# A change to a kernel

A Trainium2 kernel in raw Bass. Each change is traced through the code before it is run; then its result is given, and at the end why.

## The inputs

From the reference program:

~~~python
kernel_name = 'mk_audio_tower_d1_tok_audfeat512_r4_8d91f5'
~~~

The reference program's inputs, by name, type and shape:

~~~text
x: float32 [64, 196, 96]
L0_tok_kv_w: float32 [1152, 96]
L0_tok_kv_g: float32 [1152]
L0_tok_kv_b: float32 [1152]
L0_tok_kv_m: float32 [1152]
L0_tok_kv_v: float32 [1152]
L0_tok_q_w: float32 [384, 96]
L0_tok_q_g: float32 [384]
L0_tok_q_b: float32 [384]
L0_tok_q_m: float32 [384]
L0_tok_q_v: float32 [384]
L0_tok_proj_w: float32 [128, 768]
L0_tok_proj_g: float32 [128]
L0_tok_proj_b: float32 [128]
L0_tok_proj_m: float32 [128]
L0_tok_proj_v: float32 [128]
L0_tok_attention_biases: float32 [12, 196]
L0_tok_bias_idxs: int32 [49, 196]
L0_attn_W_Q: float32 [128, 128]
L0_attn_W_K: float32 [128, 128]
L0_attn_W_V: float32 [128, 128]
L0_attn_W_G: float32 [128, 128]
L0_attn_W_O: float32 [128, 128]
L0_attn_gn_weight: float32 [128]
L0_attn_gn_bias: float32 [128]
L0_ffn_gate_w: float32 [128, 16]
L0_ffn_w1: float32 [16, 128, 512]
L0_ffn_b1: float32 [16, 512]
L0_ffn_w2: float32 [16, 512, 128]
L0_ffn_b2: float32 [16, 128]
L0_ffn_sw1: float32 [128, 512]
L0_ffn_sb1: float32 [512]
L0_ffn_sw2: float32 [512, 128]
L0_ffn_sb2: float32 [128]
~~~

## The kernel

This version passes the check below. Parts that the changes do not touch are left out, as marked.

~~~python
import math
from contextlib import ExitStack
import numpy as np
import concourse.bass as bass
from concourse import mybir
F32 = mybir.dt.float32
BF16 = mybir.dt.bfloat16
I32 = mybir.dt.int32
ALU = mybir.AluOpType
ACT = mybir.ActivationFunctionType
AX = mybir.AxisListType
ds = bass.ds
# ... lines 13 to 27 left out
T = B * NQ
# ... lines 29 to 31 left out
NG = NP // TG
GT = TG * T2
E = 16
HID = 512
HC = HID // 128
CAP = T // E
TH = CAP // 2
EC = 8
ROW = D + E
SA, SB_ = -(-CAP // 16), 16
# ... lines 42 to 46 left out
def build(nc, d, out):
    with ExitStack() as ctx:
        tok_scope = ExitStack()
        scope = [ctx]
        def sb(name, shape, dt=F32):
            return scope[0].enter_context(nc.sbuf_tensor(name, shape, dt))
        def sem(name):
            return ctx.enter_context(nc.semaphore(name))
        bank = [ctx.enter_context(nc.psum_tensor(f"bank{k}", [128, 512], F32)) for k in range(8)]
# ... lines 56 to 68 left out
        same_expert = sb("same_expert", [128, 128])
        before = sb("before", [128, 128])
# ... lines 71 to 90 left out
        idx_f = sb("idx_f", [HALF, 2, 7 * N], I32)
# ... lines 92 to 101 left out
        neg_max = sb("neg_max", [CR, 2, CH])
        p_t = sb("p_t", [HALF, 2, ROWS])
        px_t = sb("px_t", [CA, H, T2])
        o_rec = sb("o_rec", [T2, 2, H // 2])
        o_sb = sb("o_sb", [T2, DH])
        o_u = sb("o_u", [T2, DH])
        o_a = sb("o_a", [T2, DH])
        three = sb("three", [T2, 1])
        a_t = sb("a_t", [128, DH // 128, T2])
        tok_scope.close()
        scope[0] = ctx
        hn_t = sb("hn_t", [D, T])
        hn_g = [sb(f"hn_g{p}", [D, GT]) for p in range(2)]
        rows = sb("rows", [T2, NP, ROW])
        logit = sb("logit", [T2, NP, E])
        lmax, lsum = sb("lmax", [T2, NP]), sb("lsum", [T2, NP])
        stats = sb("stats", [T2, TG, 6])
        mean_var = sb("mean_var", [T2, TG, 2])
        rstd = sb("rstd", [T2, TG])
        ln = sb("ln", [T2, TG, D])
        stats2 = sb("stats2", [T2, TG, 6])
        mean_var2 = sb("mean_var2", [T2, TG, 2])
        mean_all, rstd_all = sb("mean_all", [T2, NP]), sb("rstd_all", [T2, NP])
        hn = [sb(f"hn{p}", [T2, TG, D]) for p in range(2)]
        ret_scope = ExitStack()
        scope[0] = ret_scope
        ln_t = sb("ln_t", [D, GT])
        k_t = sb("k_t", [D, GT])
        v_sb = sb("v_sb", [T2, TG, D])
        gate_all = sb("gate_all", [T2, NP, D])
        q_heads = [sb(f"q_heads{p}", [D, RH, T2]) for p in range(2)]
        sc_tmp = sb("sc_tmp", [T2, RH // 2, T2])
        sc = [sb(f"sc{p}", [T2, RH, T2]) for p in range(2)]
        ret = sb("ret", [T2, TG * RH, RD])
        ret_c = sb("ret_c", [T2, TG * RH, RD])
        ret_sq = sb("ret_sq", [T2, TG * RH, RD])
        ret_n = sb("ret_n", [T2, TG, D])
        gmean = sb("gmean", [T2, TG * RH])
        gstd = sb("gstd", [T2, TG * RH])
        z = [sb(f"z{p}", [T2, TG, D]) for p in range(2)]
        z_t = [sb(f"z_t{p}", [D, GT]) for p in range(2)]
        ret_scope.close()
# ... lines 144 to 151 stand in the diff
        out_g = [sb(f"out_g{p}", [T2, TG, D]) for p in range(2)]
        slot = sb("slot", [T2, TG, 128], I32)
        slot_a, slot_b = sb("slot_a", [T2, TG, 128], I32), sb("slot_b", [T2, TG, 128], I32)
        hot_a = sb("hot_a", [T2, TG, EC, E, SA], BF16)
        hot_at = sb("hot_at", [T2, TG, EC, E, SA], BF16)
        hot_ap = sb("hot_ap", [T2, TG, EC, E, SA], BF16)
        hot_b = sb("hot_b", [T2, TG, EC, E, SB_], BF16)
        list_t = sb("list_t", [EG * SA, 2, EG, SB_])
        list_s = sb("list_s", [EG * SA, 2, SB_])
        list_r = sb("list_r", [2 * E, TH])
        idx_all = sb("idx_all", [TH, 2 * E], I32)
        idx2 = [sb(f"idx2{p}", [TH, 2], I32) for p in range(RING)]
        tok = [[sb(f"tok{p}{s}", [TH, ROW]) for s in range(2)] for p in range(RING)]
        tok_t = [sb(f"tok_t{p}", [D, CAP]) for p in range(2)]
        w1 = [sb(f"w1{p}", [D, HID]) for p in range(RING)]
        w2 = [sb(f"w2{p}", [128, HC, D]) for p in range(RING)]
        b1 = [sb(f"b1{p}", [128, HC]) for p in range(RING)]
        b2 = [sb(f"b2{p}", [TH, D]) for p in range(RING)]
        ehid = [sb(f"ehid{p}", [128, HC, CAP]) for p in range(2)]
        y = [[sb(f"y{p}{s}", [TH, D]) for s in range(2)] for p in range(RING)]
        small_in, wts2_in = sem("small_in"), sem("wts2_in")
        names = ("step ln_step gn_step stat_step var_ready std_ready ln_ready lt_ready lt_copied q_ready k_ready k_copied vg_ready vg_copied qm_made "
                 "sa_ready sb_ready sb_copied sa_done sb_done pv_ready ret_copied c_ready sq_ready gvar_ready gstd_ready gn_ready "
                 "pool_step z_done zs_ready zt_ready zt_copied wo_ready h2_done stats_done l_var l_std hn_ready hnt_ready hnt_copied hng_copied "
                 "rows_copied lg_ready lg_done lx_ready le_ready pr_ready xp_ready xp_copied sh_ready sh_gelu shy_ready shy_taken "
                 "cnt_ready tot_ready col_ready off_ready slot_ready slot_taken hot_ready list_ready list_done lr_ready lr_done "
                 "table_out list_out list_in idx_copied tt_ready tt_copied eh_ready eh_gelu ey_ready ey_taken y_done "
                 "scattered").split()
        (step, ln_step, gn_step, stat_step, var_ready, std_ready, ln_ready, lt_ready, lt_copied, q_ready, k_ready, k_copied, vg_ready, vg_copied, qm_made,
         sa_ready, sb_ready, sb_copied, sa_done, sb_done, pv_ready, ret_copied, c_ready, sq_ready, gvar_ready, gstd_ready, gn_ready,
         pool_step, z_done, zs_ready, zt_ready, zt_copied, wo_ready, h2_done, stats_done, l_var, l_std, hn_ready, hnt_ready, hnt_copied, hng_copied,
         rows_copied, lg_ready, lg_done, lx_ready, le_ready, pr_ready, xp_ready, xp_copied, sh_ready, sh_gelu, shy_ready, shy_taken,
         cnt_ready, tot_ready, col_ready, off_ready, slot_ready, slot_taken, hot_ready, list_ready, list_done, lr_ready, lr_done,
         table_out, list_out, list_in, idx_copied, tt_ready, tt_copied, eh_ready, eh_gelu, ey_ready, ey_taken, y_done,
         scattered) = (sem(n) for n in names)
        out_sent = [sem(f"out_sent{p}") for p in range(2)]
        tok_in = [sem(f"tok_in{p}") for p in range(RING)]
        ew_in = [sem(f"ew_in{p}") for p in range(RING)]
        out_rows = out.rearrange("(i p) c -> p i c", p=T2)
        const_in = sem("const_in")
        wts_in = sem("wts_in")
        idx_in = [sem(f"idx_in{p}") for p in range(2)]
# ... lines 194 to 219 left out
        with nc.Block() as block:
            @block.sync
            def _(sp):
# ... lines 223 to 253 left out
                for o, n in ((w_q, "w_q"), (w_k, "w_k"), (w_vg, "w_vg"), (w_o, "w_o"), (head_mask, "head_mask"), (decay, "decay"),
                             (gate_w, "gate_w"), (sw1, "sw1"), (sw2, "sw2"), (sb1, "sb1"), (same_expert, "same_expert"),
                             (before, "before"), (iota_slot, "iota_slot"), (tok_col, "tok_col"), (tile_num, "tile_num"), (diag, "diag")):
# ... lines 257 to 289 left out
            def _(pool):
# ... lines 291 to 298 left out
                def decay_b(g, u, first=False):
# ... lines 300 to 303 left out
                    nc.gpsimd.tensor_tensor(sc[u % 2][:, RH // 2:RH, :], sc_tmp[:], decay[:, RH // 2:RH, :], ALU.mult).then_inc(sb_done, 1)
                def squares(g):
                    pool.wait_ge(c_ready, g + 1)
                    nc.gpsimd.tensor_tensor(ret_sq[:], ret_c[:], ret_c[:], ALU.mult).then_inc(sq_ready, 1)
                def gate_input(g):
                    pool.wait_ge(gn_ready, g + 1)
                    nc.gpsimd.tensor_tensor(ret_n[:], ret_n[:], gn_w[:].unsqueeze(1).to_broadcast([T2, TG, D]), ALU.mult).then_inc(pool_step, 1)
                    pool.wait_ge(pool_step, 2 * g + 1)
                    nc.gpsimd.tensor_tensor(ret_n[:], ret_n[:], gn_b[:].unsqueeze(1).to_broadcast([T2, TG, D]), ALU.add).then_inc(pool_step, 1)
                    pool.wait_ge(pool_step, 2 * g + 2)
                    zg = gate_all[:, ds(TG * g, TG), :]
                    nc.gpsimd.tensor_tensor(zg, ret_n[:], zg, ALU.add).then_inc(z_done, 1)
# ... lines 316 to 347 left out
                def scatter(e, p):
                    pool.wait_ge(y_done, 2 * e + 2)
                    pool.sem_inc(pool_waited, 1)
                    for s in range(2):
                        nc.gpsimd.indirect_dma_start(out=out, out_offset=bass.IndirectOffsetOnAxis(ap=idx2[p][:, s:s + 1], axis=0),
                                                     in_=y[p][s][:], in_offset=None, compute_op=ALU.add).then_inc(scattered, 16)
# ... lines 354 to 367 left out
            def _(act):
# ... lines 369 to 522 left out
                def copy_tt(e, p):
                    act.wait_ge(tt_ready, e + 1)
                    nc.scalar.copy(tok_t[p][:], bank[0][:, 0:CAP]).then_inc(tt_copied, 1)
                def gelu_expert(e, p):
                    for c in range(HC):
                        act.wait_ge(eh_ready, 2 * e + c // 2 + 1)
                        nc.scalar.activation(ehid[p % 2][:, c, :], bank[1 + c // 2][:, (c % 2) * CAP:(c % 2 + 1) * CAP], ACT.Gelu_apprx_tanh,
# ... lines 530 to 540 left out
            def _(dve):
# ... lines 542 to 569 left out
                for n, (s, par) in enumerate(((s_qk, par_qk), (s_v, par_v))):
                    dve.wait_ge(set_act, n + 1)
                    dve.wait_ge(set_dve, setup(nc.vector.reciprocal(s[:, 0, :], s[:, 0, :])))
                    dve.wait_ge(set_dve, setup(nc.vector.tensor_tensor(s[:, 0, :], s[:, 0, :], par[:, 0, :], ALU.mult)))
                    dve.wait_ge(set_dve, setup(nc.vector.tensor_tensor(s[:, 1, :], s[:, 0, :], par[:, 2, :], ALU.mult)))
                    dve.wait_ge(set_dve, setup(nc.vector.tensor_tensor(s[:, 1, :], par[:, 1, :], s[:, 1, :], ALU.subtract)))
                    hot(3 + n)
                for o, w, n in ((q_aug, q_w, 0), (k_aug, k_w, H)):
                    setup(nc.vector.tensor_tensor(o[:, :, 0:C], w[:], s_qk[:, 0, n:n + H].unsqueeze(2).to_broadcast([KD, H, C]), ALU.mult))
                    setup(nc.vector.tensor_copy(o[:, :, C], s_qk[:, 1, n:n + H]))
                dve.wait_ge(set_dve, done[0])
                setup(nc.vector.tensor_scalar(q_aug[:], q_aug[:], -(KD ** -0.5), None, ALU.mult))
                hot(5)
                setup(nc.vector.tensor_tensor(v_aug[0:C, :, 0:VD], v_w[:].rearrange("c (h e) -> c h e", h=H),
                                              s_v[0:C, 0, 0:DH].rearrange("c (h e) -> c h e", h=H), ALU.mult))
# ... lines 585 to 587 left out
                setup(nc.vector.tensor_tensor(proj[:], proj[:], s_v[:, 0, DH:DH + D].unsqueeze(1).to_broadcast([128, DH // 128, D]), ALU.mult))
                dve.wait_ge(set_dve, done[0])
                setup(nc.vector.tensor_scalar(proj[:], proj[:], 1.0 / 6.0, None, ALU.mult))
# ... lines 591 to 596 left out
                def add_bias(k, kp, first=False, chunks=range(CH)):
                    if not first and 0 in chunks:
                        dve.wait_ge(t_ready, 3 * k - 3)
                    for c in chunks:
                        m = chunk_rows(c)
                        if c % 2 == 0:
                            dve.wait_ge(s_ready, 3 * k + c // 2 + 1)
                            dve.sem_inc(dve_waited, 1)
                        ins = nc.vector.tensor_tensor_reduce(
                            out=probs[0:m, kp, c, :], in0=s_bank[c // 2][0:m, (c % 2) * N:(c % 2 + 1) * N],
                            in1=bias_neg[0:m, c, :], scale=1.0, scalar=3.0e38, op0=ALU.add, op1=ALU.min,
                            accum_out=neg_max[0:m, kp, c:c + 1])
                        ins.then_inc(ttr_done, 1)
                def copy_pt(k, kk, t):
                    if True:
                        w = chunk_cols(t)
                        dve.wait_ge(t_ready, 3 * k + t + 1)
                        nc.vector.tensor_copy(p_t[:, :, 2 * CR * t:2 * CR * t + w],
                                              t_bank[(3 * kk + t) % 2][0:HALF, 0:4 * CR].rearrange("p (s r) -> p s r", s=2)[:, :, 0:w]).then_inc(pt_copied, 1)
                def copy_g(i, g):
                    if True:
                        dve.wait_ge(g_ready, 3 * i + g + 1)
                        nc.vector.tensor_copy(g_t[:, :, 4 * g * NQ:4 * (g + 1) * NQ].rearrange("p b (h q) -> p h b q", h=4),
                                              m_bank[g][0:CA, 0:4 * T2].rearrange("p (h b q) -> p h b q", h=4, b=2)).then_inc(g_copied, 1)
                def take_o(i, first=False):
                    for a in range(2):
                        o = m_bank[a][0:T2, 0:6 * (VD + 1)].rearrange("p (h e) -> p h e", h=6)
                        dve.wait_ge(o_ready, 2 * i + a + 1)
                        nc.vector.reciprocal(o_rec[:, a, :], o[:, :, VD]).then_inc(o_rec_done, 1)
                        dve.wait_ge(o_rec_done, 2 * i + a + 1)
                        if a == 0 and not first:
                            dve.wait_ge(a_ready, i)
                        nc.vector.tensor_tensor(o_sb[:, a * 6 * VD:(a + 1) * 6 * VD].rearrange("p (h e) -> p h e", h=6),
                                                o[:, :, 0:VD], o_rec[:, a, :].unsqueeze(2).to_broadcast([T2, 6, VD]), ALU.mult).then_inc(o_read, 1)
                def take_h(i):
                    dve.wait_ge(h_ready, i + 1)
                    nc.vector.tensor_tensor(row_of_h(i), m_bank[2][0:T2, 0:D], s_v[0:T2, 1, DH:DH + D], ALU.add).then_inc(h_copied, 1)
                def hard_swish(i, first=False):
                    dve.wait_ge(u_ready, i + 1)
                    if not first:
                        dve.wait_ge(at_ready, 2 * i)
                    nc.vector.scalar_tensor_tensor(out=o_a[:], in0=o_u[:], scalar=6.0, in1=o_sb[:], op0=ALU.min, op1=ALU.mult).then_inc(a_ready, 1)
                def body(i, first=False, second=False, last=False):
                    add_bias(2 * i + 1, 1, first=first)
                    copy_pt(2 * i, 0, 0)
# ... lines 642 to 650 stand in the diff
                    if not last:
                        add_bias(2 * i + 2, 0, chunks=range(0, 2))
                    copy_pt(2 * i + 1, 1, 2)
                    if not last:
                        add_bias(2 * i + 2, 0, chunks=range(2, CH))
                    if not first:
                        hard_swish(i - 1, first=second)
                    take_o(i, first=first)
                    if not first:
                        take_h(i - 1)
                for g in range(3):
                    copy_g(0, g)
                dve.wait_ge(bias_back, 96)
                for part in range(2):
                    nc.vector.tensor_tensor(bias_neg[:, 0:CH - 1], bias_neg[:, 0:CH - 1], bias_low[:, part, 0:CH - 1], ALU.add).then_inc(parts_done, 1)
                    m = chunk_rows(CH - 1)
                    nc.vector.tensor_tensor(bias_neg[0:m, CH - 1], bias_neg[0:m, CH - 1], bias_low[0:m, part, CH - 1], ALU.add).then_inc(parts_done, 1)
                    dve.wait_ge(parts_done, 6 + 2 * (part + 1))
                add_bias(0, 0, first=True)
                body(0, first=True)
                body(1, second=True)
                with dve.Fori(2, NP - 1) as i:
                    body(i)
                body(NP - 1, last=True)
                hard_swish(NP - 1)
                take_h(NP - 1)
                dve.wait_ge(wts2_in, WTS2)
                LN1 = 2 * TG + 1
                GN1 = 4
                def moments(g):
                    for u in range(TG):
                        nc.vector.bn_stats(stats[:, u, :], h_all[:, ds(TG * g + u, 1), :].rearrange("p a c -> p (a c)")).then_inc(ln_step, 1)
                    dve.wait_ge(ln_step, LN1 * g + TG)
                    dve.sem_inc(dve_waited, 1)
                    for u in range(TG):
                        nc.vector.bn_aggr(mean_var[:, u, :], stats[:, u, :]).then_inc(ln_step, 1)
                    dve.wait_ge(ln_step, LN1 * g + 2 * TG)
                    nc.vector.tensor_scalar_add(rstd[:], mean_var[:, :, 1], EPS).then_inc(var_ready, 1)
                def normalise(g, first=False):
                    dve.wait_ge(std_ready, g + 1)
                    nc.vector.reciprocal(rstd[:], rstd[:]).then_inc(ln_step, 1)
                    dve.wait_ge(ln_step, LN1 * g + LN1)
                    if not first:
                        dve.wait_ge(lt_ready, g)
                    for u in range(TG):
                        ins = nc.vector.tensor_scalar(ln[:, u, :], h_all[:, ds(TG * g + u, 1), :].rearrange("p a c -> p (a c)"),
                                                      mean_var[:, u, 0:1], rstd[:, u:u + 1], ALU.subtract, ALU.mult)
                    ins.then_inc(ln_ready, 1)
                def group_norm_a(g):
                    dve.wait_ge(ret_copied, g + 1)
                    nc.vector.tensor_reduce(gmean[:], ret[:], AX.X, ALU.add).then_inc(gn_step, 1)
                    dve.wait_ge(gn_step, GN1 * g + 1)
                    nc.vector.tensor_scalar(gmean[:], gmean[:], 1.0 / RD, None, ALU.mult).then_inc(gn_step, 1)
                    dve.wait_ge(gn_step, GN1 * g + 2)
                    nc.vector.tensor_tensor(ret_c[:], ret[:], gmean[:].unsqueeze(2).to_broadcast([T2, TG * RH, RD]), ALU.subtract).then_inc(c_ready, 1)
                def group_norm_b(g):
                    dve.wait_ge(sq_ready, g + 1)
                    nc.vector.tensor_reduce(gstd[:], ret_sq[:], AX.X, ALU.add).then_inc(gn_step, 1)
                    dve.wait_ge(gn_step, GN1 * g + 3)
                    nc.vector.tensor_scalar(gstd[:], gstd[:], 1.0 / RD, EPS, ALU.mult, ALU.add).then_inc(gvar_ready, 1)
                def group_norm_c(g, first=False):
# ... lines 712 to 716 left out
                    nc.vector.tensor_tensor(ret_n[:].rearrange("p u (h r) -> p (u h) r", h=RH), ret_c[:],
                                            gstd[:].unsqueeze(2).to_broadcast([T2, TG * RH, RD]), ALU.mult).then_inc(gn_ready, 1)
                def spread_q(g, u, first=False):
# ... lines 720 to 724 left out
                    nc.vector.tensor_tensor(q_heads[u % 2][:], bank[1][:, u * T2:(u + 1) * T2].unsqueeze(1).to_broadcast([D, RH, T2]),
                                            head_mask[:].unsqueeze(2).to_broadcast([D, RH, T2]), ALU.mult).then_inc(qm_made, 1)
                def decay_a(g, u, first=False):
# ... lines 728 to 731 left out
                    nc.vector.tensor_tensor(sc[u % 2][:, 0:RH // 2, :], bank[5][0:T2, 0:GT].rearrange("p (h t) -> p h t", h=TG),
                                            decay[:, 0:RH // 2, :], ALU.mult).then_inc(sa_done, 1)
# ... lines 734 to 765 left out
                def residual(g, p):
                    dve.wait_ge(wo_ready, g + 1)
                    hg = h_all[:, ds(TG * g, TG), :]
                    nc.vector.tensor_tensor(hg, bank[1 + 2 * p][0:T2, :].rearrange("p (u c) -> p u c", u=TG), hg, ALU.add).then_inc(h2_done, 1)
# ... lines 770 to 780 left out
                    nc.vector.tensor_scalar_add(rstd_all[:, ds(TG * g, TG)], mean_var2[:, :, 1], EPS).then_inc(stats_done, 1)
                residual(0, 0)
                residual(1, 1)
                moments2(0)
                with dve.Fori(1, NG // 2) as j:
                    for p in range(2):
                        residual(2 * j + p, p)
                        moments2(2 * j + p - 1)
                moments2(NG - 1)
                dve.wait_ge(stats_done, NG)
                dve.sem_inc(l_var, 1)
                dve.wait_ge(l_std, 1)
                nc.vector.reciprocal(rstd_all[:], rstd_all[:]).then_inc(stats_done, 1)
                dve.wait_ge(stats_done, NG + 1)
                def second_norm(g, p, first=False):
                    if not first:
                        dve.wait_ge(rows_copied, g - 1)
                        dve.wait_ge(hnt_ready, g - 1)
                    for u in range(TG):
                        ins = nc.vector.tensor_scalar(hn[p][:, u, :], h_all[:, ds(TG * g + u, 1), :].rearrange("p a c -> p (a c)"),
                                                      mean_all[:, ds(TG * g + u, 1)], rstd_all[:, ds(TG * g + u, 1)], ALU.subtract, ALU.mult)
                    ins.then_inc(hn_ready, 1)
                second_norm(0, 0, True)
                second_norm(1, 1, True)
                with dve.Fori(1, NG // 2) as j:
                    for p in range(2):
                        second_norm(2 * j + p, p)
                n_steps = 0
                m = [n_steps]
                def then(ins):
                    m[0] += 1
                    ins.then_inc(step, 1)
                    dve.wait_ge(step, m[0])
                dve.wait_ge(lg_done, NG)
                then(nc.vector.tensor_reduce(lmax[:], logit[:], AX.X, ALU.max))
                nc.vector.tensor_tensor(logit[:], logit[:], lmax[:].unsqueeze(2).to_broadcast([T2, NP, E]), ALU.subtract).then_inc(lx_ready, 1)
                dve.wait_ge(le_ready, 1)
                then(nc.vector.tensor_reduce(lsum[:], logit[:], AX.X, ALU.add))
                then(nc.vector.reciprocal(lsum[:], lsum[:]))
                dve.wait_ge(rows_copied, NG)
                nc.vector.tensor_tensor(rows[:, :, D:ROW], logit[:], lsum[:].unsqueeze(2).to_broadcast([T2, NP, E]), ALU.mult).then_inc(pr_ready, 1)
                dve.wait_ge(pr_ready, 1)
# ... lines 823 to 860 stand in the diff
                then(nc.vector.tensor_tensor_scan(scan_e[:], equal[:], equal[:], 0.0, ALU.add, ALU.bypass))
                nc.vector.tensor_copy(col[:, 1:2], scan_e[:, GT - 1:GT]).then_inc(col_ready, 1)
                dve.wait_ge(off_ready, 1)
                then(nc.vector.tensor_scalar(col[:, 2:3], bank[6][:, 8:9], -1.0, float(CAP), ALU.mult, ALU.add))
                then(nc.vector.tensor_tensor(col[:, 2:3], col[:, 2:3], bank[6][:, 16:17], ALU.subtract))
                then(nc.vector.scalar_tensor_tensor(out=sel[:], in0=scan_e[:], scalar=col[:, 2:3], in1=equal[:], op0=ALU.is_le, op1=ALU.mult))
                then(nc.vector.tensor_tensor(sel[:], sel[:], above[:], ALU.add))
                then(nc.vector.tensor_tensor_scan(scan_s[:], sel[:], sel[:], 0.0, ALU.add, ALU.bypass))
                nc.vector.tensor_copy(col[:, 3:4], scan_s[:, GT - 1:GT]).then_inc(col_ready, 1)
                dve.wait_ge(off_ready, 2)
                then(nc.vector.tensor_scalar(col[:, 2:3], bank[6][:, 24:25], -256.0, None, ALU.add))
                nc.vector.scalar_tensor_tensor(out=scan_e[:], in0=scan_s[:], scalar=col[:, 2:3], in1=sel[:], op0=ALU.add, op1=ALU.mult).then_inc(slot_ready, 1)
                dve.wait_ge(slot_taken, 1)
                then(nc.vector.tensor_scalar(slot[:], bank[4][0:T2, :].rearrange("p (j m) -> p j m", j=TG), 255.0, None, ALU.add))
                nc.vector.tensor_scalar(slot_a[:], slot[:], 4, None, ALU.logical_shift_right)
                then(nc.vector.tensor_scalar(slot_b[:], slot[:], SB_ - 1, None, ALU.bitwise_and))
                for j in range(TG):
                    for o, a, w in ((hot_a, slot_a, SA), (hot_b, slot_b, SB_)):
                        nc.vector.tensor_tensor(o[:, j], a[:, j, :].rearrange("p (e c) -> p c e", e=E).unsqueeze(3).to_broadcast([T2, EC, E, w]),
                                                iota_slot[:, 0:w].unsqueeze(1).unsqueeze(1).to_broadcast([T2, EC, E, w]), ALU.is_equal).then_inc(step, 1)
                m[0] += 2 * TG
                dve.wait_ge(step, m[0])
                for j in range(TG):
                    flat = hot_a[:, j].rearrange("p c e a -> p c (e a)")
                    nc.vector.tensor_scalar(hot_ap[:, j].rearrange("p c e a -> p c (e a)"), flat, tok_col[:, 0:1], None, ALU.mult)
                    nc.vector.tensor_tensor(hot_at[:, j].rearrange("p c e a -> p c (e a)"), flat,
                                            tile_num[:, j, :].unsqueeze(2).to_broadcast([T2, EC, E * SA]), ALU.mult).then_inc(hot_ready, 1)
                dve.wait_ge(list_ready, 1)
                lb = bank[5][0:EG * SA, :].rearrange("p (g k m) -> p g k m", g=2, k=2)
                lt = list_t[:].rearrange("p g e b -> p g (e b)")
                then(nc.vector.tensor_scalar(lt, lb[:, :, 1, :], float(T2), None, ALU.mult))
                then(nc.vector.tensor_tensor(lt, lb[:, :, 0, :], lt, ALU.add))
                then(nc.vector.tensor_tensor(list_t[:], list_t[:], diag[:].unsqueeze(1).to_broadcast([EG * SA, 2, EG, SB_]), ALU.mult))
                nc.vector.tensor_reduce(list_s[:], list_t[:].rearrange("p g e b -> p g b e"), AX.X, ALU.add).then_inc(list_done, 1)
                dve.wait_ge(lr_ready, 1)
                nc.vector.tensor_copy(idx_all[:], bank[6][0:TH, 0:2 * E]).then_inc(lr_done, 1)
                def take_y(e, p, first=False):
                    dve.wait_ge(ey_ready, e + 1)
                    dve.wait_ge(ew_in[p], 64 * (e // RING + 1) if isinstance(e, int) else 16 * (e - p) + 64)
                    if not first:
                        dve.wait_ge(scattered, 32 * (e - RING + 1))
                    for s in range(2):
                        nc.vector.tensor_tensor(y[p][s][:], bank[3][0:TH, s * D:(s + 1) * D], b2[p][:], ALU.add).then_inc(ey_taken, 1)
                    for s in range(2):
                        dve.wait_ge(ey_taken, 2 * e + s + 1)
                        nc.vector.tensor_scalar(y[p][s][:], y[p][s][:], tok[p][s][:, ds(D + e, 1)], None, ALU.mult).then_inc(y_done, 1)
# ... lines 907 to 912 left out
            def _(pe):
# ... lines 914 to 928 left out
                def g_product(i, g, p, first=False):
                    if g == 0:
                        pe.wait_ge(x_in[p], 32 * (i // 2 + 1) if isinstance(i, int) else 16 * (i - p) + 32)
                    if first:
                        pe.wait_ge(mat_copied, 3)
                    elif isinstance(i, int) and i == 1:
                        pe.wait_ge(g_copied, g + 1)
                    elif g < 2:
                        pe.wait_ge(o_read, 2 * i - 3 + g)
                    elif not (isinstance(i, int) and i == 2):
                        pe.wait_ge(h_copied, i - 2)
                    xs = x_t[p][:, :].rearrange("c (b y x) -> c b y x", b=2, y=RES)[:, :, ::STRIDE, ::STRIDE]
                    for h in range(4):
                        ins = nc.tensor.matmul(m_bank[g][0:CA, h * T2:(h + 1) * T2].rearrange("c (b y x) -> c b y x", b=2, y=7),
                                               qk_mat[:, 4 * g + h, :], xs, start=True, stop=True)
                    ins.then_inc(g_ready, 1)
# ... lines 945 to 952 left out
                            ins.then_inc(s_ready, 1)
                def turn_probs(k, kp, f0, first=False, groups=range(3)):
                    for t in groups:
                        pe.wait_ge(exp_done, CH * k + min(2 * t + 2, CH))
                        if not (first and t < 2):
                            pe.wait_ge(pt_copied, 3 * k + t - 1)
                        for c in range(2 * t, min(2 * t + 2, CH)):
                            m = chunk_rows(c)
                            for s in range(2):
                                o = s * 2 * CR + (c - 2 * t) * CR
                                ins = nc.tensor.transpose(t_bank[(f0 + t) % 2][0:HALF, o:o + m], probs[0:m, kp, c, s * HALF:(s + 1) * HALF], ident[0:m, 0:m])
                        ins.then_inc(t_ready, 1)
                def px_product(k, b, p, banks, waits):
                    for a in range(2):
                        pe.wait_ge(pt_copied, 3 * k + 2 + a)
                        waits(a)
                        for s in range(2):
                            ins = nc.tensor.matmul(m_bank[banks[a]][0:CA, 0:6 * NQ], x_n[p][:, 2 * b + s, :], p_t[:, s, a * 6 * NQ:(a + 1) * 6 * NQ],
                                                   start=(s == 0), stop=(s == 1))
                        ins.then_inc(px_ready, 1)
                def turn_a(i, a):
                    if a == 0:
                        pe.wait_ge(a_ready, i + 1)
                    for c in range(3):
                        ins = nc.tensor.transpose(m_bank[1 + a][:, c * T2:(c + 1) * T2], o_a[:, (3 * a + c) * 128:(3 * a + c + 1) * 128], ident[0:T2, 0:T2])
                    ins.then_inc(at_ready, 1)
                def project(i):
                    pe.wait_ge(at_copied, 2 * i + 2)
                    for c in range(DH // 128):
                        ins = nc.tensor.matmul(m_bank[2][0:T2, 0:D], a_t[:, c, :], proj[:, c, :], start=(c == 0), stop=(c == DH // 128 - 1))
                    ins.then_inc(h_ready, 1)
                def o_product(i, a, first):
                    pe.wait_ge(px_copied, 4 * i + 3 + a)
                    if a == 1 and not first:
                        pe.wait_ge(at_copied, 2 * i - 1)
                    for h in range(6):
                        ins = nc.tensor.matmul(m_bank[a][0:T2, h * (VD + 1):(h + 1) * (VD + 1)], px_t[:, 6 * a + h, :], v_aug[:, 6 * a + h, :],
                                               start=True, stop=True)
                    ins.then_inc(o_ready, 1)
                def body(i, p, first=False, last=False):
                    s_product(2 * i + 1, 1, p)
# ... lines 994 to 1002 stand in the diff
                            pe.wait_ge(g_copied, 3 * (i + 1) + 1 + a)
                        else:
                            pe.wait_ge(o_read, 2 * i - 1 + a)
                    px_product(2 * i, 0, p, (0, 1), before_px0)
                    turn_probs(2 * i + 1, 1, 3, groups=range(0, 2))
                    if not last:
                        pe.wait_ge(g_copied, 3 * (i + 1) + 3)
                        s_product(2 * i + 2, 0, 1 - p, chunks=range(0, 2))
                    turn_probs(2 * i + 1, 1, 3, groups=range(2, 3))
                    if not last:
                        s_product(2 * i + 2, 0, 1 - p, chunks=range(2, CH))
                    def before_px1(a):
                        if a == 0:
                            pe.wait_ge(px_copied, 4 * i + 1)
                        elif last:
                            pe.wait_ge(h_copied, i - 1)
                    px_product(2 * i + 1, 1, p, (0, 2), before_px1)
                    if not first:
                        pe.wait_ge(px_copied, 4 * i + 2)
                        turn_a(i - 1, 0)
                    o_product(i, 0, first)
                    if not first:
                        pe.wait_ge(px_copied, 4 * i + 4)
                        turn_a(i - 1, 1)
                    o_product(i, 1, first)
                    if not first:
                        project(i - 1)
                pe.wait_ge(ones_set, 4)
                for g in range(3):
                    g_product(0, g, 0, first=True)
                pe.wait_ge(g_copied, 3)
                pe.wait_ge(bank_read, 28)
                s_product(0, 0, 0, first=True)
                body(0, 0, first=True)
                body(1, 1)
                with pe.Fori(1, NP // 2 - 1) as j:
                    body(2 * j, 0)
                    body(2 * j + 1, 1)
                body(NP - 2, 0)
                body(NP - 1, 1, last=True)
                pe.wait_ge(o_read, 2 * NP)
# ... lines 1044 to 1066 left out
                def scores(g, u, first=False):
# ... lines 1068 to 1071 left out
                    for a, (taken, ready) in enumerate(((sa_done, sa_ready), (sb_copied, sb_ready))):
# ... lines 1073 to 1125 left out
                out_projection(0, 0, first=True)
                turn_z(2, 0)
                out_projection(1, 1, first=True)
                with pe.Fori(1, NG // 2 - 1) as j:
                    for p in range(2):
                        turn_z(2 * j + p + 1, 1 - p)
                        out_projection(2 * j + p, p)
                turn_z(NG - 1, 1)
                out_projection(NG - 2, 0)
                out_projection(NG - 1, 1)
                def turn_hn(g, p, first=False):
                    pe.wait_ge(hn_ready, g + 1)
                    if not first:
                        pe.wait_ge(hnt_copied, g - 1)
                    for u in range(TG):
                        ins = nc.tensor.transpose(bank[2 * p][:, u * T2:(u + 1) * T2], hn[p][:, u, :], ident[0:T2, 0:T2])
                    ins.then_inc(hnt_ready, 1)
                def gate(g, p, first=False):
                    pe.wait_ge(hng_copied, g + 1)
                    if first:
                        pe.wait_ge(h2_done, NG)
                    else:
                        pe.wait_ge(lg_done, g - 1)
                    for u in range(TG):
                        ins = nc.tensor.matmul(bank[1 + 2 * p][0:T2, u * E:(u + 1) * E], hn_g[p][:, u * T2:(u + 1) * T2], gate_w[:], start=True, stop=True)
                    ins.then_inc(lg_ready, 1)
                turn_hn(0, 0, first=True)
                turn_hn(1, 1, first=True)
                gate(0, 0, first=True)
                turn_hn(2, 0)
                gate(1, 1, first=True)
                with pe.Fori(1, NG // 2 - 1) as j:
                    for p in range(2):
                        turn_hn(2 * j + p + 1, 1 - p)
                        gate(2 * j + p, p)
                turn_hn(NG - 1, 1)
                gate(NG - 2, 0)
                gate(NG - 1, 1)
                pe.wait_ge(pr_ready, 2)
                for j in range(TG):
                    ins = nc.tensor.transpose(bank[4][:, j * T2:(j + 1) * T2],
                                              prob_j[:, j, :], ident[0:T2, 0:T2])
# ... lines 1168 to 1181 stand in the diff
                    for u in range(TG):
# ... lines 1183 to 1192 stand in the diff
                with pe.Fori(1, NG // 2) as j:
                    for p in range(2):
                        shared(2 * j + p, p)
                pe.wait_ge(col_ready, 1)
                nc.tensor.matmul(bank[6][:, 8:9], same_expert[:], col[:, 0:1], start=True, stop=True)
                nc.tensor.matmul(bank[6][:, 16:17], before[:], col[:, 1:2], start=True, stop=True).then_inc(off_ready, 1)
                pe.wait_ge(col_ready, 2)
                nc.tensor.matmul(bank[6][:, 24:25], before[:], col[:, 3:4], start=True, stop=True).then_inc(off_ready, 1)
                pe.wait_ge(slot_ready, 1)
                for j in range(TG):
                    ins = nc.tensor.transpose(bank[4][0:T2, j * 128:(j + 1) * 128], scan_e[:, j * T2:(j + 1) * T2], ident[:])
                ins.then_inc(slot_taken, 1)
                pe.wait_ge(hot_ready, TG)
                pe.wait_ge(shy_taken, NG)
                for g in range(2):
                    for k, hot in enumerate((hot_ap, hot_at)):
                        for j in range(TG):
                            for c in range(EC):
                                ins = nc.tensor.matmul(bank[5][0:EG * SA, (2 * g + k) * 128:(2 * g + k + 1) * 128],
                                                       hot[:, j, c, g * EG:(g + 1) * EG, :].rearrange("p e a -> p (e a)"),
                                                       hot_b[:, j, c, g * EG:(g + 1) * EG, :].rearrange("p e b -> p (e b)"),
                                                       start=(j == 0 and c == 0), stop=(j == TG - 1 and c == EC - 1))
                ins.then_inc(list_ready, 1)
                pe.wait_ge(list_in, 32)
                nc.tensor.transpose(bank[6][0:TH, 0:2 * E], list_r[:], ident[0:2 * E, 0:2 * E]).then_inc(lr_ready, 1)
                def turn_tok(e, p):
                    pe.wait_ge(tok_in[p], 32 * (e // RING + 1) if isinstance(e, int) else (32 // RING) * (e - p) + 32)
                    for s in range(2):
                        ins = nc.tensor.transpose(bank[0][:, s * TH:(s + 1) * TH], tok[p][s][:, 0:D], ident[0:TH, 0:TH])
                    ins.then_inc(tt_ready, 1)
                def hidden(e, p, first=False):
                    pe.wait_ge(ew_in[p], 64 * (e // RING + 1) if isinstance(e, int) else 16 * (e - p) + 64)
                    pe.wait_ge(tt_copied, e + 1)
                    for c in range(HC):
                        if not first and c % 2 == 0:
                            pe.wait_ge(eh_gelu, HC * (e - 1) + c + 2)
                        ins = nc.tensor.matmul(bank[1 + c // 2][:, (c % 2) * CAP:(c % 2 + 1) * CAP], w1[p][:, c * 128:(c + 1) * 128], tok_t[p % 2][:],
                                               start=True, stop=True)
                        if c % 2:
                            ins.then_inc(eh_ready, 1)
                def output(e, p, first=False):
# ... lines 1234 to 1263 left out
def constants():
# ... lines 1265 to 1272 left out
    return {
        "decay": decay.astype(f),
        "head_mask": (np.arange(D)[:, None] // RD == np.arange(RH)[None, :]).astype(f),
        "same_expert": same.astype(f),
# ... lines 1277 to 1323 left out
~~~

## The check

Each version is built for the chip and then run in the instruction-level simulator with its race detector on. The run must end, and the outputs must be finite and agree with the reference within bounds. A version can fail by a data race, a semaphore race, a deadlock, NaN or inf, wrong values, a read of memory that it has not written, or a refusal by the build. The simulator fills memory that was never written with NaN and refuses most reads of bytes that still belong to an earlier tile.

## Change 1, to the kernel above

~~~diff
--- before.py
+++ after.py
@@ -144,8 +144,10 @@
         scope[0] = ctx
         prob_j = sb("prob_j", [T2, TG, E * EC])
         xp = sb("xp", [128, GT])
-        thr, cand, bit, mask = (sb(n, [128, 1], I32) for n in ("thr", "cand", "bit", "mask"))
-        cnt = sb("cnt", [128, 1])
+        thr = sb("thr", [128, 1], I32)
+        digit = sb("digit", [128, 2, 3], I32)
+        cand, mask, flip = (sb(n, [128, 3], I32) for n in ("cand", "mask", "flip"))
+        cnt = sb("cnt", [128, 3])
         above, equal, scan_e, sel, scan_s = (sb(n, [128, GT]) for n in ("above", "equal", "scan_e", "sel", "scan_s"))
         col = sb("col", [128, 4])
         hid = [sb(f"hid{p}", [128, HC, GT]) for p in range(2)]
@@ -642,9 +644,9 @@
                     copy_pt(2 * i, 0, 1)
                     if not last:
                         copy_g(i + 1, 0)
+                        copy_g(i + 1, 1)
                     copy_pt(2 * i, 0, 2)
                     if not last:
-                        copy_g(i + 1, 1)
                         copy_g(i + 1, 2)
                     for t in range(2):
                         copy_pt(2 * i + 1, 1, t)
@@ -823,38 +825,45 @@
                 nc.vector.tensor_copy(prob_j[:].rearrange("p j (e c) -> p c j e", e=E),
                                       rows[:, :, D:ROW].rearrange("p (c j) e -> p c j e", j=TG)).then_inc(pr_ready, 1)
                 nc.vector.memset(thr[:], 0)
-                nc.vector.memset(bit[:], 1 << 30)
+                for k in range(1, 4):
+                    nc.vector.memset(digit[:, 0, k - 1:k], k << 29)
+                    nc.vector.memset(digit[:, 1, k - 1:k], (k ^ (k - 1)) << 29)
                 dve.wait_ge(xp_ready, 1)
                 then(nc.vector.tensor_copy(xp[:], bank[4][:, 0:GT]))
                 then(nc.vector.tensor_tensor(h_all[:], h_all[:], sb2[:].unsqueeze(1).to_broadcast([T2, NP, D]), ALU.add))
                 n_steps = m[0]
-                SEARCH = 5
+                SEARCH = 7
                 def search(q, base):
-                    nc.vector.tensor_tensor(cand[:], thr[:], bit[:], ALU.bitwise_or).then_inc(step, 1)
+                    nc.vector.tensor_tensor(cand[:], thr[:].to_broadcast([128, 3]), digit[:, 0, :], ALU.bitwise_or).then_inc(step, 1)
                     dve.wait_ge(step, base + 1)
-                    nc.vector.tensor_scalar(above[:], xp[:], cand[:].bitcast(F32), None, ALU.is_ge, ALU.add, accum_out=cnt[:]).then_inc(cnt_ready, 1)
+                    for k in range(3):
+                        ins = nc.vector.tensor_scalar(above[:], xp[:], cand[:, k:k + 1].bitcast(F32), None, ALU.is_ge, ALU.add, accum_out=cnt[:, k:k + 1])
+                    ins.then_inc(cnt_ready, 1)
                     dve.wait_ge(tot_ready, q + 1)
-                    nc.vector.tensor_scalar(mask[:], bank[6][:, 0:1], CAP - 0.5, -1.0, ALU.is_ge, ALU.mult).then_inc(step, 1)
+                    nc.vector.tensor_scalar(mask[:], bank[6][:, 0:3], CAP - 0.5, -1.0, ALU.is_ge, ALU.mult).then_inc(step, 1)
                     dve.wait_ge(step, base + 2)
-                    nc.vector.tensor_tensor(cand[:], mask[:], bit[:], ALU.bitwise_and).then_inc(step, 1)
-                    nc.vector.tensor_scalar(bit[:], bit[:], 1, None, ALU.logical_shift_right).then_inc(step, 1)
-                    dve.wait_ge(step, base + 4)
-                    nc.vector.tensor_tensor(thr[:], thr[:], cand[:], ALU.bitwise_or).then_inc(step, 1)
+                    nc.vector.tensor_tensor(flip[:], mask[:], digit[:, 1, :], ALU.bitwise_and).then_inc(step, 1)
+                    dve.wait_ge(step, base + 3)
+                    nc.vector.tensor_tensor(thr[:], thr[:], flip[:, 0:1], ALU.bitwise_xor).then_inc(step, 1)
+                    nc.vector.tensor_tensor(flip[:, 1:2], flip[:, 1:2], flip[:, 2:3], ALU.bitwise_xor).then_inc(step, 1)
+                    nc.vector.tensor_scalar(digit[:], digit[:], 2, None, ALU.logical_shift_right).then_inc(step, 1)
                     dve.wait_ge(step, base + 5)
+                    nc.vector.tensor_tensor(thr[:], thr[:], flip[:, 1:2], ALU.bitwise_xor).then_inc(step, 1)
+                    dve.wait_ge(step, base + 7)
                 def shared(g, p, base, first=False):
-                    for q in range(4):
-                        search(4 * g + q, base + SEARCH * q)
+                    for q in range(2):
+                        search(2 * g + q, base + SEARCH * q)
                     dve.wait_ge(shy_ready, g + 1)
                     if not first:
                         dve.wait_ge(out_sent[p], 16 * ((g - p) // 2) if isinstance(g, int) else 8 * (g - p))
                     nc.vector.tensor_tensor(out_g[p][:], bank[5 + 2 * p][0:T2, :].rearrange("p (u c) -> p u c", u=TG),
                                             h_all[:, ds(TG * g, TG), :], ALU.add).then_inc(shy_taken, 1)
                 shared(0, 0, n_steps, True)
-                shared(1, 1, n_steps + 4 * SEARCH, True)
+                shared(1, 1, n_steps + 2 * SEARCH, True)
                 with dve.Fori(1, NG // 2) as j:
                     for p in range(2):
-                        shared(2 * j + p, p, n_steps + 4 * SEARCH * (2 * j + p))
-                m[0] += 4 * SEARCH * NG
+                        shared(2 * j + p, p, n_steps + 2 * SEARCH * (2 * j + p))
+                m[0] += 2 * SEARCH * NG
                 t_f = thr[:].bitcast(F32)
                 nc.vector.tensor_scalar(above[:], xp[:], t_f, None, ALU.is_gt, ALU.add, accum_out=col[:, 0:1])
                 then(nc.vector.tensor_scalar(equal[:], xp[:], t_f, None, ALU.is_equal))
@@ -994,9 +1003,9 @@
                     turn_probs(2 * i, 0, 0, first=first, groups=range(0, 2))
                     if not last:
                         g_product(i + 1, 0, 1 - p)
+                        g_product(i + 1, 1, 1 - p)
                     turn_probs(2 * i, 0, 0, groups=range(2, 3))
                     if not last:
-                        g_product(i + 1, 1, 1 - p)
                         g_product(i + 1, 2, 1 - p)
                     def before_px0(a):
                         if not last:
@@ -1168,14 +1177,13 @@
                 ins.then_inc(xp_ready, 1)
                 def shared(g, p, first=False):
                     def total(q):
-                        pe.wait_ge(cnt_ready, 4 * g + q + 1)
-                        nc.tensor.matmul(bank[6][:, 0:1], same_expert[:], cnt[:], start=True, stop=True).then_inc(tot_ready, 1)
+                        pe.wait_ge(cnt_ready, 2 * g + q + 1)
+                        nc.tensor.matmul(bank[6][:, 0:3], same_expert[:], cnt[:], start=True, stop=True).then_inc(tot_ready, 1)
                     for c in range(HC):
                         if not first:
                             pe.wait_ge(sh_gelu, HC * (g - 1) + c + 1)
                         nc.tensor.matmul(bank[c][:, 0:GT], sw1[:, c * 128:(c + 1) * 128], hn_t[:, ds(GT * g, GT)], start=True, stop=True).then_inc(sh_ready, 1)
-                        if c % 2:
-                            total(c // 2)
+                    total(0)
                     pe.wait_ge(sh_gelu, HC * g + HC)
                     if not first:
                         pe.wait_ge(shy_taken, g)
@@ -1183,10 +1191,8 @@
                         for c in range(HC):
                             ins = nc.tensor.matmul(bank[5 + 2 * p][0:T2, u * D:(u + 1) * D], hid[p][:, c, u * T2:(u + 1) * T2], sw2[:, c, :],
                                                    start=(c == 0), stop=(c == HC - 1))
-                        if u == 1:
-                            total(2)
                     ins.then_inc(shy_ready, 1)
-                    total(3)
+                    total(1)
                 pe.wait_ge(xp_ready, 1)
                 shared(0, 0, first=True)
                 shared(1, 1)
~~~

### Trace

**Step 1, inventory.**
- Allocation: `bit` goes. `digit` [128,2,3] and `flip` [128,3] arrive. `cand`, `mask` and `cnt` become three wide.
- DVE `body`: `copy_g(i + 1, 1)` moves ahead of `copy_pt(2 * i, 0, 2)` (g_t, m_bank[1], g_ready, g_copied, t_ready, pt_copied).
- DVE search: six memsets into `digit`, a radix-4 round, SEARCH = 7, two rounds per group (step, cnt_ready, tot_ready, bank[6] columns 0:3).
- PE `body`: `g_product(i + 1, 1, 1 - p)` moves ahead of group 2 of `turn_probs`.
- PE `shared`: two `total` calls per group instead of four, with N = 3.

**Step 2, sizes.** `bank[...].rearrange("p (u c) -> p u c", u=TG)` with 512 columns and D = 128 gives TG = 4. `prob_j` views NP as (c j) with c = EC = 8, so NP = 32 and NG = 8. The old search ran 4·8 = 32 rounds on bits 30..0 plus an empty one. The new one runs 16 rounds of two bits.
Space: the old tensors took 20 bytes a partition and the new ones take 4+24+36+12 = 76. The growth is small and the total cannot be formed from the printed lines.

**Step 3, do the digits find the same threshold?** Row 0 is k<<29: 0x20000000, 0x40000000, 0x60000000. All fit in int32 and have at most two significant bits, so they are exact in fp32 too. Row 1 is (k^(k-1))<<29, that is 1, 3, 1 times 2^29.
- Counts do not rise as the candidate rises, so the masks are 000, 100, 110 or 111. The XORs give 0, 1, 1^3 = 2, 1^3^1 = 3, the right digit.
- Round 0: the candidates as floats are about 1e-19, 2.0 and 3.7e19, none a NaN. Softmax values stay below 2, so bit 30 stays clear and later candidates are at most 0x3FFFFFFF.
- Middle round 7: shift 14, bits 16 and 15; the lower bits of thr are still zero, so OR adds cleanly.
- Round 15: shift 30. Row 0 is 0, 1, 1 and row 1 is 0, 1, 0. Only mask 2 matters, and it sets bit 0 exactly when the count at thr|1 reaches CAP - 0.5.

The resulting thr is the same 31-bit value as before.

**Step 4, operands.** `thr[:].to_broadcast([128, 3])` stretches a size-1 free dimension; both inputs are int32 in SBUF starting at partition 0. `cand[:, k:k + 1].bitcast(F32)` is a [P,1] fp32 scalar. `mask` takes one PSUM input, bank[6][:, 0:3], and writes -1 or 0 as int32. AND, XOR and shift act on raw 32-bit lanes; the Trainium skill's page on DVE scalar operands and raw-bit mode states these are exact. The accumulator output `cnt` is fp32. The total matmul writes [128,3], 12 bytes in one bank. Nothing here is illegal.

**Step 5, step counts by hand.** With base b: cand brings b+1, waited. mask b+2, waited. flip b+3, waited. Then thr b+4, flip[1] b+5, digit b+6, and the wait is b+5. Can another increment meet b+5? All come from one in-order DVE stream, so the fifth is flip[1]'s. `take_y` likewise issues two `ey_taken` increments and then waits for the lower one. The final XOR needs thr (4) and flip[1] (5), both covered. It brings b+7, waited.
The next round reads thr and digit only after b+7. Group 0 starts at n_steps, group 1 at +14, group 7 at +98, and the end is +112 = `2 * SEARCH * NG`, so the later `then` calls start from the true value.

**Step 6, read-after-write and overwrites on DVE.** Are the `digit` memsets finished before round 0? Two `then` operations with completion waits follow them on the same FIFO engine, so yes. Is digit overwritten while read? Its readers cand (b+1) and flip (b+3) are both waited before the shift. `flip[:, 1:2]` is rewritten after b+3, and the neighbouring thr XOR reads only column 0.

Three compares write `above[:]` back to back with no wait. Does a race follow? All three write from one engine, and nobody reads `above` between them. The PSUM page says the queue is strict FIFO, and the hazard the VectorE page measured without a semaphore is a read after a write; here no compare reads the previous output. Their accumulators go to separate columns. The final `above` is written after the search. This is an ordered same-engine overwrite, though the Trainium skill does not say how a race detector treats it; it remains the least certain spot.

**Step 7, cnt and bank 6 across engines.** The last compare increments `cnt_ready`; FIFO order covers the earlier two, the same shape as `ln_ready` after its loop. PE reads cnt after `cnt_ready` 2g+q+1. DVE rewrites cnt only after `tot_ready` for that round. The next total writes columns 0:3 only after the next `cnt_ready`, which follows the mask read by a completed wait on b+2. Columns 8, 16 and 24 lie clear of 0:3, and the sw1, sw2 products use banks 0..3, 5 and 7. No bank 6 collision.

**Step 8, can the shared phase deadlock?** g = 0: PE issues four hidden products, total(0) waits cnt 1, DVE has produced it and waits tot 1. DVE then produces cnt 2 and waits tot 2. PE waits for sh_gelu 4 (ACT, fed by sh_ready), makes the output, increments shy_ready, then total(1) sees cnt 2. DVE gets tot 2 and takes shy_ready 1. g = 1: total(0) waits cnt 3, which DVE reaches after taking output 0; PE had already signalled it. `shy_taken` g is met by then. g = 7 needs cnt 15 and 16, and DVE makes 16 in all. The circle never closes. Could `hid[p]` be overwritten early with fewer totals between? Its new values need sh_ready of group g, which PE issues after the group g-2 output products in program order, and matmuls complete in order.

**Step 9, the moved g_product and copy_g.** PE order is now s_product(2i+1), groups 0–1, g0, g1, group 2, g2. DVE order is pt0, pt1, g0, g1, pt2, g2. These match.
- i = 0: g_product(1,1) waits g_copied 2, met by the initial `copy_g(0, g)`. DVE's wait is g_ready 5, signalled before group 2.
- i = 1: g_product(2,1) waits o_read 2·2-3+1 = 2, from take_o(0) at the end of DVE body(0), so it does not depend on group 2.
- Middle i = 10: o_read 20, from take_o(9). i = 30 needs 60, from take_o(29). i = 31: `last` skips both.

Group 2 needs pt_copied 3k+1, from pt0, issued ahead of the copies. Counts stay in order 0, 1, 2, so before_px0's `3 * (i + 1) + 1 + a` still names the same copies.

Is m_bank[1] free? Its previous user is o_product(i-1,1), read by take_o, which o_read 2i closes. Is g_t still being read? s_product(2i+1) precedes g_product(i+1,1) on PE and completes first, so g_ready orders copy_g(i+1,1) behind it. s_product(2i+2) still waits g_copied 3(i+1)+3.

**Step 10, weighing.** No certain fault was found. The riskiest new access is the triple unsynchronised write of `above[:]`, closed by FIFO order on one engine, with `dve.wait_ge(tot_ready, q + 1)` closing it against the next round. The next riskiest, the lower wait `dve.wait_ge(step, base + 5)`, is closed by in-order increments. The forecast is a pass, with a small chance that the same-engine overwrite is reported as a data race.

Verdict before the run: it passes the check (chance of passing: 86 in 100).

### Result

The version failed with a data race.

~~~text
RaceCondition: Single-core race (core 0)
WRITE(above) without proper synchronization with prior op WRITE(above) which is DVE instruction #1539, but this WRITE is only synchronized with DVE instructions through #1538.
Prior Instruction I-2477 : DVE TensorScalarPtr wait:S[step]>=6 out=[dt.float32@above_set:[[392, 128], [1, 392]], dt.float32@cnt_set:[[3, 128], [1, 1]]] in=[dt.float32@xp_set:[[392, 128], [1, 392]], dt.float32@cand_set:[[3, 128], [1, 1]]] op0=AluOpType.is_ge reverse0=False op1=AluOpType.add reverse1=False apply_transpose=False is_tensor_scalar_addr=False is_scalar_tensor_tensor=False is_tensor_tensor_scan=False negate_second_output=False 
Current Instruction I-2478 : DVE TensorScalarPtr out=[dt.float32@above_set:[[392, 128], [1, 392]], dt.float32@cnt_set+1:[[3, 128], [1, 1]]] in=[dt.float32@xp_set:[[392, 128], [1, 392]], dt.float32@cand_set+1:[[3, 128], [1, 1]]] op0=AluOpType.is_ge reverse0=False op1=AluOpType.add reverse1=False apply_transpose=False is_tensor_scalar_addr=False is_scalar_tensor_tensor=False is_tensor_tensor_scan=False negate_second_output=False 
~~~

## Trying a fix

The message names two compares of one `for k in range(3)` pass. The prior one, I-2477, is DVE instruction #1539 with accumulator `cnt_set` offset 0; the current one, I-2478, has offset 1. Both write all 392 columns of `above`. I-2477 waits for `step` 6, while I-2478 carries no wait and is synchronized only through #1538. The new loop, which writes `above[:]` three times, brings this about; the old round had one compare, closed by `tot_ready`. Step 6 saw the spot but dismissed it on queue order, which does not prove completion of the earlier write. A repair must supply a wait or an explicit drain, or separate outputs. `equal` and `scan_e` have the same shape and first serve after the search, so they can take two of the outputs without changing counts or space.

~~~diff
--- before.py
+++ after.py
@@ -838,5 +838,5 @@
                     dve.wait_ge(step, base + 1)
                     for k in range(3):
-                        ins = nc.vector.tensor_scalar(above[:], xp[:], cand[:, k:k + 1].bitcast(F32), None, ALU.is_ge, ALU.add, accum_out=cnt[:, k:k + 1])
+                        ins = nc.vector.tensor_scalar((above, equal, scan_e)[k][:], xp[:], cand[:, k:k + 1].bitcast(F32), None, ALU.is_ge, ALU.add, accum_out=cnt[:, k:k + 1])
                     ins.then_inc(cnt_ready, 1)
                     dve.wait_ge(tot_ready, q + 1)
~~~

The three compares now write disjoint tensors and disjoint `cnt` columns. The next round reuses them only after `tot_ready`, which follows `cnt_ready` from the third compare. The later real writes of `equal` and `scan_e` follow the search. No count or allocation changes. Remaining risks are earlier users of the bytes under `equal` and `scan_e`, now written sooner, and the wait for `base + 5` beside a sixth increment. Both look ordered, so a pass is likely. Chance of passing: 88 in 100.

The patched version passed the check.

The run confirms that separate outputs remove the race and that the borrowed tensors are free during the search; it does not test the version on a chip, where it was not run. The patch cures the fault: the three compares now write disjoint bytes. It adds no wait and keeps the whole change. What it gives up is `equal` and `scan_e` as untouched space until the search ends. That the bytes under these two tensors are free so early rests partly on lines left out; the pass bears it out for the simulator.

## Why change 1 failed

The deciding rule comes from the message: a second DVE write of the same bytes needs a wait that covers the first one's completion, or an explicit drain, although both run on one engine. The kernel before the change had one compare per round, and `dve.wait_ge(tot_ready, q + 1)`, fed by that compare's `cnt_ready`, stood before the next write of `above`.

On a chip (not run) this overlap should do no harm: nobody reads `above` inside the search, the final `above` is written after later waits, and the used results go to separate `cnt` columns. The hazard that the Trainium skill's VectorE page measures is a stale read after a write.

The trace in hindsight. Step 6 reached the exact lines, asked whether a race follows, and answered "an ordered same-engine overwrite". Step 10 then treated it as "closed by FIFO order on one engine". FIFO issue was taken for completion. The step's test, that nobody reads `above` in between, shows that the values are harmless but does not order two writes.

The code gave the hint: `then` increments and waits after each DVE operation passed to it, and unwaited runs such as `ln[:, u, :]` or the `digit` memsets write disjoint bytes. Step 7 compared the `cnt` columns with `ln_ready`, a fair match for them, but `above[:]` had no such separation.

Step 10's wait on `tot_ready` protects the next round, not the compares within one round. Steps 3, 5, 7 and 9 hold, and the patched version's pass showed no second fault behind the first.

To carry over. When one DVE instruction with a scratch output becomes a loop that keeps only the accumulator, check that each pass writes its own scratch bytes or waits on the previous pass's completion. This checker reports two DVE writes of the same bytes with no wait or explicit drain between them, even if the bytes are never read. The accumulating matmuls on PE, which write the same PSUM bytes without a wait between them, pass it.
